# A change to a kernel

A Trainium2 kernel in Tile. Each change is traced through the code before it is run; then its result is given, and at the end why.

## The inputs

From the reference program:

~~~python
kernel_name = 'mk_sandwich_d1_jaxref_r4_050e3d'
_drawn_inputs = setup_inputs
def setup_inputs(seed: int=0):
    np.random.seed(seed)
    _w = jnp.asarray
    def _L0_attn_setup():
        import jax, jax.numpy as jnp
        import numpy as np
        H = 1024
        D = H // 4
        key = jax.random.key(seed)
        k1, k2, k3, k4, k5 = jax.random.split(key, 5)
        x = jax.random.normal(k1, (4, 1024, H), dtype=jnp.float32)
        s_in = 1.0 / np.sqrt(H)
        Wqkv = jax.random.normal(k2, (H, 3 * D), dtype=jnp.float32) * s_in
        bqkv = jax.random.normal(k3, (3 * D,), dtype=jnp.float32) * 0.01
        Wo = jax.random.normal(k4, (D, H), dtype=jnp.float32) * (1.0 / np.sqrt(D))
        bo = jax.random.normal(k5, (H,), dtype=jnp.float32) * 0.01
        return {'x': x, 'Wqkv': Wqkv, 'bqkv': bqkv, 'Wo': Wo, 'bo': bo}
    _L0_attn_in = _L0_attn_setup()
    def _L0_ffn_setup():
        import jax, jax.numpy as jnp
        import numpy as np
        D = 1024
        F = 2752
        B, S = (4, 512)
        key = jax.random.key(seed)
        k_x, k_g, k_u, k_d = jax.random.split(key, 4)
        scale = 0.02
        return {'x': jax.random.normal(k_x, (B, S, D), dtype=jnp.float32), 'W_gate': jax.random.normal(k_g, (F, D), dtype=jnp.float32) * scale, 'W_up': jax.random.normal(k_u, (F, D), dtype=jnp.float32) * scale, 'W_down': jax.random.normal(k_d, (D, F), dtype=jnp.float32) * scale}
    _L0_ffn_in = _L0_ffn_setup()
    _d = {'L0_attn_x': _L0_attn_in['x'], 'L0_attn_Wqkv': _L0_attn_in['Wqkv'], 'L0_attn_bqkv': _L0_attn_in['bqkv'], 'L0_attn_Wo': _L0_attn_in['Wo'], 'L0_attn_bo': _L0_attn_in['bo'], 'L0_ffn_W_gate': _L0_ffn_in['W_gate'], 'L0_ffn_W_up': _L0_ffn_in['W_up'], 'L0_ffn_W_down': _L0_ffn_in['W_down']}
    _x0 = _d['L0_attn_x']
    _d['L0_attn_x'] = jax.random.normal(jax.random.fold_in(jax.random.key(seed), 1), (1, 2048, 1024), dtype=_x0.dtype)
    del _x0
    return _d
def setup_inputs(seed=0):
    import zlib
    import numpy as np
    out = dict(_drawn_inputs(seed))
    spreads = {}
    factors = {}
    for name, (base, spread) in spreads.items():
        noise = np.random.default_rng([zlib.crc32(name.encode()), seed]).standard_normal(out[name].shape)
        drawn = base * np.exp(spread * noise) if base else spread * noise
        out[name] = jnp.asarray(drawn.astype(out[name].dtype))
    for name, factor in factors.items():
        out[name] = (out[name] * factor).astype(out[name].dtype)
    return out
~~~

## The kernel

This version passes the check below. Parts that the changes do not touch are left out, as marked.

~~~python
from contextlib import ExitStack, nullcontext
import concourse.bass as bass
import concourse.tile as tile
from concourse import mybir
from concourse.masks import make_identity
from concourse._compat import with_exitstack
F32 = mybir.dt.float32
F32R = mybir.dt.float32r
AF = mybir.ActivationFunctionType
ALU = mybir.AluOpType
AX = mybir.AxisListType
PSUM = bass.MemoryType.PSUM
P = 128
T = 2048
C = 1024
D = 256
F = 2752
NT = T // P
NC_ = C // P
G = 512
NG = T // G
TB = G // P
FB = F // P
FR = F - FB * P
NKB = T // P
EPS = 1e-5
NPAIR = 10
HS = ("A11", "A12", "A22", "S1", "S2", "S3", "S4")
@with_exitstack
def block_kernel(ctx, tc, x, xt, wqk, wqk_t, wv, bqk, bv, wo, bo, wgu, wlast, wd, out):
    nc = tc.nc
    def pool(name, side=None, **kw):
        return tc.alloc_tile_pool(name=name, bufs=1, side=side, reuse_waits="tile", **kw)
    def tl(p, shape, dt, name):
        return p.tile(shape, dt, tag=name, name=name, bufs=1)
    cpool = pool("const")
    ident = tl(cpool, [P, P], F32, "ident")
    make_identity(nc, ident)
    bqk_s = tl(cpool, [P, 4], F32, "bqk_s")
    bv_s = tl(cpool, [P, D], F32, "bv_s")
    bo_s = tl(cpool, [P, C], F32, "bo_s")
    mhalf = tl(cpool, [P, 16], F32, "mhalf")[:, 0:1]
    nc.vector.memset(mhalf, -0.5)
    ys = [tl(cpool, [P, 32], F32, f"ys{i}") for i in range(2 * TB)]
    NSM = 8
    small = [tl(cpool, [P, 32], F32, f"small{i}") for i in range(NSM)]
    small_n = [0]
    def small_tile():
        small_n[0] += 1
        return small[small_n[0] % NSM]
    bank_pool = pool("banks", space=PSUM)
    bank = [tl(bank_pool, [P, 512], F32, f"bank{i}") for i in range(8)]
    dram = ctx.enter_context(tc.tile_pool(name="dram", bufs=1, space=bass.MemoryType.DRAM))
    q_d = [tl(dram, [P, 2, G], F32, f"q_d{g}") for g in range(NG)]
    mr_d = [tl(dram, [P, 2 * TB], F32, f"mr_d{g}") for g in range(NG)]
    xT_d = [tl(dram, [C, G], F32, f"xT_d{g}") for g in range(NG)]
    at_d = [tl(dram, [P, C], F32, f"at_d{t}") for t in range(NT)]
    x1_d = [tl(dram, [P, C], F32, f"x1_d{t}") for t in range(NT)]
    hd = [[{n: tl(dram, [P, 512], F32, f"hd{s}_{p}_{n}") for n in HS} for p in range(NPAIR)] for s in range(2)]
    xs_d = [[tl(dram, [P, C], F32, f"xs_d{c}_{k}") for k in range(2)] for c in range(NC_ // 2)]
    td = [{n: tl(dram, [P, 512], F32, f"td{p}_{n}") for n in ("T1", "T2", "T3", "T4")} for p in range(NPAIR)]
    hr_d = [[tl(dram, [P, 512], F32, f"hr_d{s}_{k}") for k in range(2)] for s in range(2)]
    hl_d = [[tl(dram, [FR, 512], F32, f"hl_d{s}_{k}") for k in range(2)] for s in range(2)]
    a1 = tl(cpool, [P, 4, 2, 512], F32R, "a1")
    a2 = tl(cpool, [P, 8, 2, 512], F32R, "a2")
    f4 = [tl(cpool, [P, C], F32, f"f4_{i}") for i in range(5)]
    f2p = [tl(cpool, [P, C], F32, f"f2p{i}") for i in range(2)]
    f2 = [f2p[i // 2][:, (i % 2) * 512 : (i % 2) * 512 + 512] for i in range(4)] + [tl(cpool, [P, 512], F32, "f2_4")]
    rpool = pool("right", side="right")
    kx = tl(rpool, [P, 8, 2, 512], F32R, "kx")
    wvo = tl(rpool, [P, 4, 2, 512], F32R, "wvo")
    qa = tl(rpool, [P, 2, 2, 512], F32R, "qa")
    def slot(t, i):
        return t[:, i, :, :]
    def f32(ap):
        return ap.bitcast(F32)
    def split(hi, lo, src, lo_engine=None):
        nc.scalar.copy(hi, src)
        (lo_engine or nc.vector).tensor_tensor(lo, src, f32(hi), ALU.subtract)
    def norm_stats(halves, pin=None):
        s = small_tile()
        for i, h in enumerate(halves):
            b = nc.vector.bn_stats(s[:, 6 * i : 6 * i + 6], h)
            if pin:
                pin(b)
        nc.vector.bn_aggr(s[:, 12:14], s[:, 0:12])
        nc.vector.tensor_scalar(s[:, 14:15], s[:, 13:14], EPS, None, ALU.add)
        nc.gpsimd.tensor_tensor(s[:, 15:16], s[:, 14:15], mhalf, ALU.pow)
        return s[:, 12:13], s[:, 15:16], s
    def mm3(o, w, m, first, last, pin=lambda i: i):
        pin(nc.tensor.matmul(o, w[0], m[0], start=first, stop=False))
        pin(nc.tensor.matmul(o, w[0], m[1], start=False, stop=False))
        return pin(nc.tensor.matmul(o, w[1], m[0], start=False, stop=last))
    def kT(d, g):
        return slot(kx, 4 * d + g)
    late_v = []
    def vt(k, h=slice(0, 2)):
        return (a1 if k < 8 else late_v[0]).rearrange("p a b c -> p (a b c)").rearrange("p (k h d) -> p k h d", h=2, d=D)[:, k % 8, h, :]
    qst = f2[0:2]
    vst = [f2[4][:, 0:D], f2[4][:, D:]]
    wv_s = wvo.rearrange("p a b c -> p (a b c)").rearrange("p (k h d) -> p k h d", h=2, d=D)
    wqk_pool = pool("wqk", side="right")
    wqk_s = [tl(wqk_pool, [P, 8, 2, P], F32R, f"wqk{i}") for i in range(4)]
    x0_pool = pool("x0", side="right")
    xT = [tl(x0_pool, [P, 8, 2, G], F32R, "xT0"), a2]
    stage_pool = pool("stage")
    stage = [tl(stage_pool, [P, C], F32, f"stage{i}") for i in range(4)]
    wqk_raw = stage
    col_room = [f4[0:4], stage[0:2] + f4[0:2], stage, f4[0:4]]
    row_room = [f4[0:4], f4[2:4] + stage[2:4], f4[0:4], f4[0:4]]
    wv_raw = f4[4], f2p[1]
    mr_raw = [f2p[0]] * 3 + [f4[2]]
    mr = [f2p[1]] * 3 + [f4[3]]
    yg = ys[4:8]
    nws = ys[4][:, 16:20]
    nwv = f4[4][:, 256:512]
    WARM = 20
    pin = tc.keep_in_program_order
    L, R = slice(0, 512), slice(512, 1024)
    free = lambda i: i
    def load(dst, src):
        pin(nc.sync.dma_start(dst, src))
    def load_cols(g, c0, n, r):
        load(r[:, : n * G].rearrange("p (c t) -> p c t", c=n), xt[c0 * P : (c0 + n) * P, g * G : (g + 1) * G].rearrange("(c p) t -> p c t", p=P))
    def load_row(g, tb):
        t = g * TB + tb
        load(row_room[g][tb], x[t * P : (t + 1) * P, :])
    def x_parts(g, c0, n, r):
        d = xT[g % 2][:, c0 : c0 + n, :, :]
        v = r[:, : n * G].rearrange("p (c t) -> p c t", c=n)
        pin(nc.scalar.copy(d[:, :, 0, :], v))
        pin(nc.vector.tensor_tensor(d[:, :, 1, :], v, f32(d[:, :, 0, :]), ALU.subtract))
    def m_of(g, tb):
        return yg[g][:, 2 * tb : 2 * tb + 1]
    def r_of(g, tb):
        return yg[g][:, 2 * tb + 1 : 2 * tb + 2]
    def row_stats(g, tb):
        s, r = small_tile(), row_room[g][tb]
        for i, h in enumerate((L, R)):
            pin(nc.vector.bn_stats(s[:, 6 * i : 6 * i + 6], r[:, h]))
        pin(nc.vector.bn_aggr(yg[g][:, 2 * tb : 2 * tb + 2], s[:, 0:12]))
        pin(nc.vector.tensor_scalar(s[:, 14:15], r_of(g, tb), EPS, None, ALU.add))
        nc.gpsimd.tensor_tensor(r_of(g, tb), s[:, 14:15], mhalf, ALU.pow)
    def row_stats_scalar(g, tb):
        s, r = small_tile(), row_room[g][tb]
        pin(nc.scalar.activation(r, r, AF.Identity, accum_out=s[:, 0:1]))
        pin(nc.gpsimd.tensor_scalar(s[:, 1:2], s[:, 0:1], -1.0 / C, None, ALU.mult))
        pin(nc.scalar.activation(r, r, AF.Square, bias=s[:, 1:2], accum_out=s[:, 2:3]))
        pin(nc.gpsimd.tensor_scalar(m_of(g, tb), s[:, 0:1], 1.0 / C, None, ALU.mult))
        pin(nc.gpsimd.tensor_scalar(s[:, 3:4], s[:, 2:3], 1.0 / C, EPS, ALU.mult, ALU.add))
        pin(nc.gpsimd.tensor_tensor(r_of(g, tb), s[:, 3:4], mhalf, ALU.pow))
    def store_mr(g):
        load(mr_d[g], yg[g][:, 0 : 2 * TB])
    def load_mr(g):
        load(mr_raw[g], mr_d[g].rearrange("p k -> (p k)").partition_broadcast(P))
    def turn_mr(g):
        pin(nc.scalar.copy(
            mr[g].rearrange("q (k b p) -> q k b p", k=2, b=TB), mr_raw[g].rearrange("q (p b k) -> q k b p", k=2, b=TB)
        ))
    def qk(g, i, b, pin=pin):
        xg = xT[g % 2]
        for c in range(8):
            mm3(b, (wqk_s[i][:, c, 0, :], wqk_s[i][:, c, 1, :]), (xg[:, c, 0, :], xg[:, c, 1, :]), c == 0, c == 7, pin)
    def qk_out(g, i, b, pin=pin):
        s, bias = qst[i % 2], bqk_s[:, i : i + 1]
        pin(nc.vector.scalar_tensor_tensor(s, mr[g][:, L], nws[:, i : i + 1], b, ALU.mult, ALU.add))
        pin(nc.vector.tensor_tensor(s, s, mr[g][:, R], ALU.mult))
        if i < 2 or g == 0:
            dst = kT(i, g) if i < 2 else qa[:, i - 2, :, :]
            pin(nc.scalar.activation(dst[:, 0, :], s, AF.Identity, bias=bias))
            pin(nc.vector.scalar_tensor_tensor(dst[:, 1, :], s, bias, f32(dst[:, 0, :]), ALU.add, ALU.subtract))
        else:
            pin(nc.scalar.activation(s, s, AF.Identity, bias=bias))
            pin(nc.sync.dma_start(q_d[g][:, i - 2, :], s))
    def v_block(g, tb, b, pin=pin):
        xg = xT[g % 2]
        cols = slice(tb * P, (tb + 1) * P)
        for c in range(8):
            pin(nc.tensor.matmul(b, xg[:, c, 0, cols], wv_s[:, c, :, :].rearrange("p a f -> p (a f)"), start=(c == 0), stop=False))
            pin(nc.tensor.matmul(b[:, D:], xg[:, c, 1, cols], wv_s[:, c, 0, :], start=False, stop=(c == 7)))
    def v_out(g, tb, b, both=True, pin=pin):
        k, s = g * TB + tb, vst[tb % 2]
        pin(nc.vector.scalar_tensor_tensor(s, nwv, m_of(g, tb), b[:, :D], ALU.mult, ALU.add))
        if both:
            pin(nc.vector.tensor_tensor(s, b[:, D:], s, ALU.add))
        pin(nc.vector.scalar_tensor_tensor(s, s, r_of(g, tb), bv_s, ALU.mult, ALU.add))
        pin(nc.scalar.copy(vt(k, 0), s))
        pin(nc.vector.tensor_tensor(vt(k, 1), s, f32(vt(k, 0)), ALU.subtract))
    def scores(i, j, pin=lambda i: i):
        cols = slice((i % TB) * P, (i % TB + 1) * P)
        q = qa if i < TB else qs[(i // TB) % 2]
        for d in range(2):
            k = kT(d, j)
            mm3(bank[j], (q[:, d, 0, cols], q[:, d, 1, cols]), (k[:, 0, :], k[:, 1, :]), d == 0, d == 1, pin)
        nc.vector.tensor_reduce(ys[i % 4][:, j : j + 1], bank[j], AX.X, ALU.max)
    def idle_turns(n):
        for _ in range(n):
            pin(nc.tensor.transpose(bank[0][:, 0:P], ident, ident))
    def wv_pair(j):
        r = wv_raw[j // 2][:, (j % 2) * 512 : (j % 2) * 512 + 512].rearrange("p (c f) -> p c f", f=D)
        return wv_s[:, 2 * j : 2 * j + 2, 0, :], wv_s[:, 2 * j : 2 * j + 2, 1, :], r
    def load_wv(j):
        load(wv_pair(j)[2], wv[:, 2 * j : 2 * j + 2, :])
    def hi(dst, src):
        pin(nc.scalar.copy(dst, src))
    def lo(dst, src, h):
        pin(nc.vector.tensor_tensor(dst, src, f32(h), ALU.subtract))
    def wv_hi(j):
        h, _, r = wv_pair(j)
        hi(h, r)
    def wv_lo(j):
        h, l, r = wv_pair(j)
        lo(l, r, h)
    def wqk_load(i):
        load(wqk_raw[i].rearrange("p (c f) -> p c f", f=P), wqk[i])
    def wqk_split(i):
        r = wqk_raw[i].rearrange("p (c f) -> p c f", f=P)
        hi(wqk_s[i][:, :, 0, :], r)
        lo(wqk_s[i][:, :, 1, :], r, wqk_s[i][:, :, 0, :])
    vb = bank[6], bank[7], bank[4], bank[5]
    def v_part(c, kind):
        xp, wp = ((0, 0), (0, 1), (1, 0))[kind]
        for tb in range(TB):
            cols = slice(tb * P, (tb + 1) * P)
            pin(nc.tensor.matmul(vb[tb][:, :D], xT[0][:, c, xp, cols], wv_s[:, c, wp, :], start=(kind == 0 and c == 0), stop=(kind == 2 and c == 7)))
    idle_turns(WARM)
    r0 = f4[0]
    def load_wv1(c):
        load(wv_raw[0][:, c * D : (c + 1) * D], wv[:, c, :])
    for c in range(2):
        load_cols(0, c, 1, r0[:, c * G :])
        load_wv1(c)
    for j in range(1, 4):
        load_cols(0, 2 * j, 2, f4[j])
        load_wv(j)
    wqk_load(0)
    wqk_load(1)
    load(bv_s, bv.partition_broadcast(P))
    load(bqk_s, bqk)
    pin(nc.scalar.copy(ys[0][:, 0:1], mhalf))
    ones = kx[:, 1, 0, 0:P]
    pin(nc.scalar.activation(ones, ident, AF.Identity, bias=-1.0, scale=0.0))
    for c in range(2):
        h, l, r = (t[:, c, :] for t in wv_pair(0))
        pin(nc.vector.tensor_copy(h, r))
        x_parts(0, c, 1, r0[:, c * G :])
        lo(l, r, h)
        v_part(c, 0)
        if c == 0:
            idle_turns(3)
    for c in range(2):
        v_part(c, 2)
        v_part(c, 1)
    for j in range(1, 4):
        x_parts(0, 2 * j, 2, f4[j])
        wv_hi(j)
        wv_lo(j)
        for kind in (0, 1, 2):
            v_part(2 * j, kind)
            v_part(2 * j + 1, kind)
    w = f4[4]
    wsum = kx[:, 0, 0, :].rearrange("p (h d) -> p h d", h=2)
    cols1, row1 = (lambda n: load_cols(1, 2 * n, 2, col_room[1][n])), (lambda tb: load_row(1, tb))
    load_row(0, 0)
    load_row(0, 1)
    wqk_load(2)
    load_row(0, 2)
    load_row(0, 3)
    wqk_split(0)
    cols1(0)
    wqk_load(3)
    qk(0, 0, bank[0])
    wqk_split(1)
    cols1(1)
    row_stats(0, 0)
    cols1(2)
    row_stats(0, 1)
    cols1(3)
    pin(nc.gpsimd.tensor_tensor(w, w, f2p[1], ALU.add))
    pin(nc.gpsimd.tensor_tensor(w[:, L], w[:, L], w[:, R], ALU.add))
    pin(nc.gpsimd.tensor_tensor(w[:, 0:256], w[:, 0:256], w[:, 256:512], ALU.add))
    qk(0, 1, bank[1])
    wqk_split(2)
    row_stats(0, 2)
    row1(0)
    row_stats(0, 3)
    row1(1)
    store_mr(0)
    row1(2)
    x_parts(1, 0, 2, col_room[1][0])
    qk(0, 2, bank[2])
    wqk_split(3)
    load_mr(0)
    row1(3)
    def load_sum(i):
        load(col_room[1][i], wqk_t[i * P : (i + 1) * P, :])
    def take_sum(i):
        pin(nc.scalar.activation(col_room[1][i], col_room[1][i], AF.Identity, scale=-1.0, accum_out=nws[:, i : i + 1]))
    load_sum(0)
    x_parts(1, 2, 2, col_room[1][1])
    load_sum(1)
    hi(wsum[:, 0, :], w[:, 0:256])
    lo(wsum[:, 1, :], w[:, 0:256], wsum[:, 0, :])
    for k in range(2):
        pin(nc.tensor.matmul(vb[0][:, D:], ones, wsum[:, k, :], start=(k == 0), stop=(k == 1)))
    qk(0, 3, bank[3])
    for n in range(2, 4):
        x_parts(1, 2 * n, 2, col_room[1][n])
        load_sum(n)
    for tb in range(2):
        row_stats_scalar(1, tb)
        load_row(2, tb + 2)
    hi(nwv, vb[0][:, D:])
    v_out(0, 0, vb[0], False)
    turn_mr(0)
    for tb in range(1, TB):
        v_out(0, tb, vb[tb], False)
        take_sum(tb - 1)
    take_sum(TB - 1)
    load(bo_s, bo.partition_broadcast(P))
    qraw = f4[4].rearrange("p (d q) -> p d q", d=2)
    pair = [(f4[0], f4[1]), (f4[2], f4[3]), (f2p[0], f2p[1])]
    wo_s = wvo.rearrange("p a b c -> p (a b c)").rearrange("p (d h c) -> p d h c", d=2, h=2)
    pT = [a2[:, 4 * i : 4 * i + 4, :, :].rearrange("p a b c -> p (a b c)").rearrange("p (k h q) -> p k h q", h=2, q=P) for i in range(2)]
    o_s = [f2[4][:, 0:D], f2[4][:, D:]]
    EARLY = 2 * TB
    def o_of(i):
        return o_s[i % 2] if i < NT - 1 else xe[:, 0:D]
    def q_load(g):
        nc.sync.dma_start(qraw, q_d[g])
    def q_split(g, pin=lambda i: i):
        q = qs[g % 2]
        pin(nc.scalar.copy(q[:, :, 0, :], qraw))
        nc.vector.tensor_tensor(q[:, :, 1, :], qraw, f32(q[:, :, 0, :]), ALU.subtract)
    def softmax(i):
        s = ys[i % 4]
        nc.vector.tensor_reduce(s[:, 4:5], s[:, 0:4], AX.X, ALU.max)
        nc.vector.tensor_scalar(s[:, 5:6], s[:, 4:5], -1.0 / 16.0, None, ALU.mult)
        for j in range(4):
            nc.scalar.activation(p_s[:, j * 512 : j * 512 + 512], bank[j], AF.Exp, bias=s[:, 5:6], scale=1.0 / 16.0, accum_out=s[:, 8 + j : 9 + j])
        nc.vector.tensor_reduce(s[:, 12:13], s[:, 8:12], AX.X, ALU.add)
        nc.vector.reciprocal(s[:, 13:14], s[:, 12:13])
    def turn(i, j):
        b = bank[(4, 7)[j % 2]]
        for n in range(4):
            k = 4 * j + n
            nc.tensor.transpose(b[:, n * P : (n + 1) * P], p_s[:, k * P : (k + 1) * P], ident)
        d = pT[i % 2][:, 4 * j : 4 * j + 4, :, :]
        split(d[:, :, 0, :], d[:, :, 1, :], b.rearrange("p (n q) -> p n q", n=4))
    def attend(i):
        b = bank[6]
        p = pT[i % 2]
        o = o_of(i)
        if i == NT - 1:
            for k in range(NKB):
                for j, (h, l) in enumerate(((0, 0), (0, 1), (1, 0))):
                    nc.tensor.matmul(b[:, :D], p[:, k, h, :], vt(k, l), start=(k == 0 and j == 0), stop=(k == NKB - 1 and j == 2))
            nc.scalar.copy(o, b[:, :D])
            return
        for k in range(NKB):
            nc.tensor.matmul(b, p[:, k, 0, :], vt(k).rearrange("p h d -> p (h d)"), start=(k == 0), stop=False)
            nc.tensor.matmul(b[:, D:], p[:, k, 1, :], vt(k, 0), start=False, stop=(k == NKB - 1))
        nc.scalar.copy(o, b[:, :D])
        nc.vector.tensor_tensor(o, b[:, D:], o, ALU.add)
    last_o = [None, None]
    def turn_o(i, pin=lambda i: i):
        b = bank[5][:, 0:D]
        for d in range(2):
            t = pin(nc.tensor.transpose(b[:, d * P : (d + 1) * P], o_of(i)[:, d * P : (d + 1) * P], ident))
        b = b.rearrange("p (d q) -> p d q", d=2)
        last_o[0] = nc.scalar.copy(oTs[i % 2][:, :, 0, :], b)
        last_o[1] = pin(nc.vector.tensor_tensor(oTs[i % 2][:, :, 1, :], b, f32(oTs[i % 2][:, :, 0, :]), ALU.subtract))
        return t
    def proj(i):
        a = pair[i % 3][0] if i < EARLY else f4[i % 2] if i < NT - 1 else xe
        oT = oTs[i % 2]
        for h, b in ((1, bank[5]), (0, bank[7])):
            cols = slice(h * 512, h * 512 + 512)
            for d in range(2):
                m = mm3(b, (oT[:, d, 0, :], oT[:, d, 1, :]), (wo_s[:, d, 0, cols], wo_s[:, d, 1, cols]), d == 0, d == 1)
            nc.vector.scalar_tensor_tensor(a[:, cols], b, ys[i % 4][:, 13:14], bo_s[:, cols], ALU.mult, ALU.add)
        if i >= EARLY:
            nc.sync.dma_start(at_d[i], a)
        return m
    def out_stats(t, a):
        m, r, s = norm_stats([a[:, 0:512], a[:, 512:1024]], tc.keep_in_program_order if t >= EARLY else None)
        nc.gpsimd.tensor_scalar(s[:, 16:17], m, r, -1.0, ALU.mult, ALU.mult)
        return r, s
    def residual(t, a, xt, st=None, pin=lambda i: i):
        r, s = st or out_stats(t, a)
        pin(nc.scalar.activation(a, a, AF.Identity, bias=s[:, 16:17], scale=r))
        (nc.gpsimd if t >= EARLY else nc.vector).tensor_tensor(xt, xt, a, ALU.add)
        nc.sync.dma_start(x1_d[t], xt)
        m, r, s = norm_stats([xt[:, 0:512], xt[:, 512:1024]])
        nc.gpsimd.tensor_scalar(s[:, 16:17], m, r, -1.0, ALU.mult, ALU.mult)
        nc.scalar.activation(a, xt, AF.Identity, bias=s[:, 16:17], scale=r)
    cols = lambda g, n: load_cols(g, 2 * n, 2, col_room[g][n])
    parts = lambda g: [x_parts(g, 2 * n, 2, col_room[g][n]) for n in range(4)]
    cols(2, 0)
    cols(2, 1)
    load_row(2, 0)
    load_row(2, 1)
    qk_out(0, 0, bank[0])
    for tb in range(2):
        v_block(1, tb, vb[tb])
        v_out(1, tb, vb[tb])
        if tb == 0:
            row_stats_scalar(1, 2)
            qk_out(0, 1, bank[1])
    row_stats_scalar(1, 3)
    cols(2, 2)
    cols(2, 3)
    store_mr(1)
    qk_out(0, 2, bank[2])
    x_parts(2, 0, 2, col_room[2][0])
    qk_out(0, 3, bank[3])
    load_mr(1)
    x_parts(2, 2, 2, col_room[2][1])
    for tb in range(2, 4):
        v_block(1, tb, vb[tb])
        v_out(1, tb, vb[tb])
    x_parts(2, 4, 2, col_room[2][2])
    x_parts(2, 6, 2, col_room[2][3])
    turn_mr(1)
    for i in range(4):
        qk(1, i, bank[i])
        qk_out(1, i, bank[i])
        row_stats_scalar(2, i)
        load_row(3, i)
    store_mr(2)
    load_mr(2)
    stage_pool.release()
    v_pool = pool("v")
    late_v.append(tl(v_pool, [P, 4, 2, 512], F32R, "a1b"))
    for tb in range(TB):
        v_block(2, tb, vb[tb])
        v_out(2, tb, vb[tb])
        row_stats_scalar(3, tb)
        cols(3, tb)
    store_mr(3)
    turn_mr(2)
    for i in range(4):
        qk(2, i, bank[i])
        if i == 0:
            parts(3)
            load_mr(3)
        if i == 1:
            turn_mr(3)
        qk_out(2, i, bank[i])
    for i in range(4):
        qk(3, i, vb[i])
        qk_out(3, i, vb[i])
        for j in ((), (0, 1, 2), (3,), ())[i]:
            scores(0, j, pin)
# ... lines 455 to 472 left out
    def wo_split(d):
        pin(nc.scalar.copy(wo_s[:, d, 0, :], wr[d]))
        pin(nc.vector.tensor_tensor(wo_s[:, d, 1, :], wr[d], f32(wo_s[:, d, 0, :]), ALU.subtract))
    def xpose(t, a, b, banks):
        for hf in range(2):
            o = banks[hf]
            for j in range(4):
                cb = 4 * hf + j
                nc.tensor.transpose(o[:, j * P : (j + 1) * P], a[:, cb * P : (cb + 1) * P], ident)
            s = b[:, hf * 512 : hf * 512 + 512]
            nc.scalar.copy(s, o)
            d = xT_d[t // TB][hf * 512 : hf * 512 + 512, (t % TB) * P : (t % TB + 1) * P]
            nc.sync.dma_start(d.rearrange("(j p) t -> p j t", p=P), s.rearrange("p (j t) -> p j t", j=4))
    def two(t):
        return t.rearrange("p (j n) -> p j n", j=2)
    def by_half(t):
        return t.rearrange("p (j c) h n -> p j c h n", j=2)
    def load_xq(r, g, cb):
        nc.sync.dma_start(two(r), xT_d[g].rearrange("(j c p) t -> c p j t", j=2, p=P)[cb])
    def split_xq(dst, cb, r):
        d = by_half(dst)
        split(d[:, :, cb, 0, :], d[:, :, cb, 1, :], two(r))
    q2 = [qa, qb]
    a1b = late_v[0]
    XQ = {"B11": (xb, 0), "B21": (xb, 4), "T1": (kx, 0), "T3": (kx, 4), "T4": (a1, 0), "B22": (a1b, 0)}
    def xq(name, cb):
        if name == "T2":
            return q2[cb // 2][:, cb % 2, :, :]
        t, c = XQ[name]
        return t[:, c + cb, :, :]
    def split_x(name, cb, src):
        d = xq(name, cb)
        split(d[:, 0, :], d[:, 1, :], src)
    L, R = slice(0, 512), slice(512, 1024)
    def sum_x(r1, r2):
        add = lambda o, a, b, op: nc.vector.tensor_tensor(o, a, b, op)
        add(r2[:, R], r2[:, R], r2[:, L], ALU.subtract)
        add(r2[:, L], r2[:, L], r1[:, L], ALU.subtract)
        add(r1[:, L], r2[:, R], r1[:, L], ALU.add)
        add(r1[:, R], r1[:, R], r1[:, L], ALU.subtract)
    def build_x(g, cb, r1, r2):
        load_xq(r1, g, cb)
        load_xq(r2, g + 1, cb)
        split_xq(xb, cb, r1)
        split_x("B22", cb, r2[:, R])
        sum_x(r1, r2)
        split_x("T2", cb, r1[:, L])
        split_xq(kx, cb, r2)
        split_x("T4", cb, r1[:, R])
    pin = tc.keep_in_program_order
    def split_later(dst, src):
        pin(nc.scalar.copy(dst[:, :, 0, :], src))
        pin(nc.vector.tensor_tensor(dst[:, :, 1, :], src, f32(dst[:, :, 0, :]), ALU.subtract))
    def first_load(cb, r1, r2):
        load_xq(r1, 0, cb)
        load_xq(r2, 1, cb)
    def first_sums(cb, r1, r2):
        split_later(by_half(xb)[:, :, cb], two(r1))
        sum_x(r1, r2)
        nc.sync.dma_start(xs_d[cb][0], r1)
        nc.sync.dma_start(xs_d[cb][1], r2)
    class First:
        def __init__(self, dst, halves):
            self.dst, self.halves = dst, halves
        def load(self, r):
            self.r = r
            for h, d in zip((L, R), self.halves):
                nc.sync.dma_start(r[:, h], d)
        def use(self):
            if len(self.dst) == 1:
                split_later(self.dst[0], two(self.r))
                return
            for h, d in zip((L, R), self.dst):
                pin(nc.scalar.copy(d[:, 0, :], self.r[:, h]))
                pin(nc.vector.tensor_tensor(d[:, 1, :], self.r[:, h], f32(d[:, 0, :]), ALU.subtract))
    t13 = [First([by_half(kx)[:, :, cb]], (xs_d[cb][1][:, L], xs_d[cb][1][:, R])) for cb in range(4)]
    t2 = [First([q2[n]], (xs_d[2 * n][0][:, L], xs_d[2 * n + 1][0][:, L])) for n in range(2)]
    t4 = [First([a1[:, cb], a1b[:, cb]], (xs_d[cb][0][:, R], xT_d[1][(4 + cb) * P : (5 + cb) * P, :])) for cb in range(4)]
    class Ring:
        def __init__(self, tiles):
            self.idle = list(tiles)
        def get(self):
            return self.idle.pop(0)
        def free(self, t):
            self.idle.append(t)
    flat = lambda t: t.rearrange("p a b c -> p (a b c)")
    slots = Ring([])
    raws = Ring([f4[4], f2p[0], f2p[1], wr[0]])
    raws2 = Ring([])
    class Feeder:
        def __init__(self):
            self.loads, self.preps = [], []
        def pump(self):
            went = True
            while went:
                went = False
                if self.loads and self.loads[0][0]():
                    self.loads.pop(0)[1]()
                    went = True
                if self.preps and self.preps[0][0]():
                    self.preps.pop(0)[1]()
                    went = True
# ... lines 575 to 577 left out
        def need(self):
            assert self.t is not None
            return self.t
        def done(self):
            slots.free(self.t)
            self.t = None
            feed.pump()
    def w4(t):
        return t.rearrange("p (c h f) -> p c h f", h=2, f=P)
    def d4(t):
        return t.rearrange("p (x h n) -> p x h n", x=2, h=2)
    class Pair:
        def __init__(self, *src):
            self.src = src
            self.s = {}
            one, two_, three, four = Slot(), Slot(), Slot(), Slot()
            self.slot = [one, two_, three, four]
            self.at = {"A11": (one, 0), "A12": (one, 4), "S2": (two_, 0), "S1": (two_, 4), "S3": (three, 0), "S4": (three, 4), "A22": (four, 0)}
        def queue_load(self):
            feed.loads.append((lambda: len(raws.idle) >= 2, self.load))
        def load(self):
            self.r = [raws.get(), raws.get()]
            for r, w in zip(self.r, self.src):
                self.loading = nc.sync.dma_start(r.rearrange("p (c f) -> p c f", f=P), w)
            self.loaded = True
        loaded = False
        hold = None
        def put(self, slot, src, c0=0):
            if c0 == 0:
                slot.t = slots.get()
            n = src.shape[1] // P
            d = w4(slot.t)[:, c0 : c0 + n]
            split(d[:, :, 0, :], d[:, :, 1, :], src.rearrange("p (c f) -> p c f", f=P))
        def prep(self, i):
# ... lines 612 to 614 left out
            elif i == 1:
                s2 = f2[4]
                nc.vector.tensor_tensor(g1[:, L], g1[:, L], g2[:, L], ALU.subtract)
                nc.vector.tensor_tensor(g2[:, L], g2[:, L], g2[:, R], ALU.add)
                nc.vector.tensor_tensor(s2, g2[:, R], g1[:, L], ALU.subtract)
                nc.vector.tensor_tensor(g1[:, R], g1[:, R], s2, ALU.subtract)
                a, b = self.hold or (None, None)
                with tc.issue_after(a) if a else nullcontext(), tc.issue_after(b) if b else nullcontext():
# ... lines 623 to 630 left out
        def queue_prep(self, i):
            feed.preps.append((lambda: self.loaded and len(slots.idle) > 0, lambda: self.prep(i)))
    class Single(Pair):
        def __init__(self, src):
            self.src = src
            self.one = Slot()
            self.at = {"A11": (self.one, 0), "A12": (self.one, 4)}
        def queue_load(self):
            feed.loads.append((lambda: len(raws.idle) >= 1, self.load))
        def load(self):
            self.r = raws.get()
            nc.sync.dma_start(self.r.rearrange("p (c f) -> p c f", f=P), self.src)
            self.loaded = True
        def prep(self, i):
            self.put(self.one, self.r)
            raws.free(self.r)
    class Step:
        def __init__(self, t, s, half=False):
            self.src, self.half = (t, s), half
            self.slot = Slot()
        loaded = False
        def queue(self):
            feed.loads.append((lambda: len(raws.idle) >= 1, self.load))
            feed.preps.append((lambda: self.loaded and len(slots.idle) > 0, self.prep))
        def load(self):
            self.r = r = raws.get()
            t, s = self.src
            if self.half:
                nc.sync.dma_start(r[0:FR, L], t)
                nc.sync.dma_start(r[0:FR, R], s)
                nc.sync.dma_start(r[FR : 2 * FR, R], s)
            else:
                nc.sync.dma_start(r[:, L], t)
                nc.sync.dma_start(r[:, R], s)
            self.loaded = True
        def prep(self):
            self.slot.t = slots.get()
            v, r = d4(self.slot.t), self.r
            if self.half:
                nc.gpsimd.memset(f32(v[FR : 2 * FR, 1, 1, :]), 0.0)
                nc.scalar.copy(v[:, 1, 0, :], r[:, R])
                nc.vector.tensor_tensor(v[0:FR, 1, 1, :], r[0:FR, R], f32(v[0:FR, 1, 0, :]), ALU.subtract)
                split(v[0:FR, 0, 0, :], v[FR : 2 * FR, 0, 0, :], r[0:FR, L])
            else:
                split(v[:, :, 0, :], v[:, :, 1, :], two(r))
            raws.free(r)
    def mmc(o, w, m, first, last, chained, pin=lambda m: m):
        for n, (i, j) in enumerate(((0, 0), (0, 1), (1, 0))):
            one = nc.tensor.matmul(o, w[i], m[j], start=first and n == 0, stop=last and n == 2, skip_group_check=chained)
            if n == 0:
                pin(one)
    def prod(o, w, a, b, first=True, behind=None):
        slot, c0 = w.at[a]
        v = w4(slot.need())
        for cb in range(4):
            x = xq(b, cb)
            with tc.issue_after(behind) if behind and cb == 2 else nullcontext():
                mmc(o, (v[:, c0 + cb, 0, :], v[:, c0 + cb, 1, :]), (x[:, 0, :], x[:, 1, :]), first and cb == 0, cb == 3, not first)
    def add(o, a, b, op=ALU.add):
        nc.vector.tensor_tensor(o, a, b, op)
    def silu(o, a):
        nc.scalar.activation(o, a, AF.Silu)
    def gate_up(s, p, wg, wu, bg, jobs, behind=None):
# ... lines 694 to 696 left out
        def background():
            if job:
                job.pop(0)()
        def put(name, t):
            nc.sync.dma_start(hd[s][p][name], t)
# ... lines 702 to 753 left out
        add(u22, g12, g22)
        add(u12, g11, g12, ALU.subtract)
        add(u11, u22, g11, ALU.subtract)
        add(g12, g21, u11, ALU.subtract)
        put("S1", u22)
        put("S3", u12)
# ... lines 760 to 801 left out
    def load_down(p):
        for r, fb in zip(f4[0:2], (p, p + NPAIR)):
            nc.sync.dma_start(r, wd[fb * P : (fb + 1) * P, :])
    def down_weights(p):
        r1, r2 = f4[0:2]
        pin(nc.vector.tensor_tensor(r2[:, R], r2[:, R], r1[:, R], ALU.subtract))
        add(r1[:, R], r1[:, R], r1[:, L], ALU.subtract)
        add(r1[:, L], r2[:, R], r1[:, L])
        add(r2[:, L], r2[:, L], r1[:, L], ALU.subtract)
        for n, t in (("T1", r1[:, R]), ("T3", r2[:, R]), ("T2", r1[:, L]), ("T4", r2[:, L])):
            nc.sync.dma_start(td[p][n], t)
    def wd_half(fb, j):
        return wd[fb * P : fb * P + (P if fb < FB else FR), j * 512 : j * 512 + 512]
    class Down:
        def __init__(self, s):
            def steps(a, t):
                return [Step(t(p), hd[s][p][a]) for p in range(NPAIR)]
            def rest(k, j):
                return [Step(wd_half(2 * NPAIR, j), hr_d[s][k]), Step(wd_half(FB, j), hl_d[s][k], True)]
# ... lines 821 to 832 left out
        def queue(self):
            for _, _, steps in self.groups:
                for st_ in steps:
                    st_.queue()
    def mm_step(o, step, t, first, last, chained, pin=lambda m: m, part=slice(0, 512), place=None):
        v = d4(step.slot.need())
        cols = slice(t * P, (t + 1) * P)
        o = o[:, place or part]
        if step.half:
            pin(nc.tensor.matmul(o, v[:, 1, 0, cols], v[:, 0, 0, part], start=first, stop=False, skip_group_check=chained))
            nc.tensor.matmul(o, v[:, 1, 1, cols], v[:, 0, 0, part], start=False, stop=last, skip_group_check=chained)
        else:
            mmc(o, (v[:, 1, 0, cols], v[:, 1, 1, cols]), (v[:, 0, 0, part], v[:, 0, 1, part]), first, last, chained, pin)
    PARTS = slice(0, 256), slice(256, 512)
# ... lines 847 to 870 left out
    def finish(t, s, yt, spare=None, kept=False, parted=False):
# ... lines 872 to 882 left out
        nc.scalar.activation(yt[:, R], yt[:, R], AF.Identity, bias=s[:, 16:17])
        nc.vector.tensor_scalar(yt[:, L], yt[:, L], s[:, 12:13], None, ALU.subtract)
        o = yt if kept else xt_
        for i, h in enumerate((L, slice(512, 768), slice(768, 1024)) if parted else (L, R)):
            nc.vector.scalar_tensor_tensor(o[:, h], yt[:, h], s[:, 15:16], xt_[:, h], ALU.mult, ALU.add)
            (nc.sync if spare is None or i % 2 == 0 else nc.scalar).dma_start(out[t * P : (t + 1) * P, h], o[:, h])
# ... lines 889 to 892 left out
        def background():
            if job:
                job.pop(0)()
        parted = TB - 1 if s else None
        def stats(k, h):
            if k == parted:
                for q in (2 * h, 2 * h + 1):
                    stats_of_part(k, q)
            else:
                nc.vector.bn_stats(ys[k][:, 6 * h : 6 * h + 6], y[k][:, (L, R)[h]])
        def stats_of_part(k, q):
            nc.vector.bn_stats(ys[k][:, 6 * q : 6 * q + 6], y[k][:, 256 * q : 256 * q + 256])
        def copy(k, h, b):
            nc.scalar.copy(y[k][:, (L, R)[h]], b)
        def onto(k, h, b):
            add(y[k][:, (L, R)[h]], b, y[k][:, (L, R)[h]])
        def after_p1(t):
            copy(t, 0, A[t])
        def after_p2(t):
            onto(t, 0, B[t])
            stats(t, 0)
        def after_p6(t):
            copy(t, 1, A[t])
        def after_p7(t):
            copy(TB + t, 1, A[t])
            onto(TB + t, 1, B[t])
        def after_p4(t):
            copy(TB + t, 0, A[t])
            stats(TB + t, 0)
        def after_rest(t):
            onto(TB + t, 1, A[t])
            stats(TB + t, 1)
            finish((2 * s + 1) * TB + t, ys[TB + t], y[TB + t], x1[TB + t])
# ... lines 926 to 943 left out
    X, Y = bank[0:4], bank[4:8]
    half = []
    for s in range(2):
# ... lines 947 to 963 left out
        dn.queue()
    room = [(f4[2], f4[3]), (wr[1], xe)]
    sts = {}
    for i in range(NT):
# ... lines 968 to 972 left out
        if i == NT - 1:
            for f in order[:2]:
                f.use()
            for f, r in zip(order[4:6], f4[2:4]):
                f.load(r)
        if more:
            scores(i + 1, 0)
# ... lines 980 to 998 left out
        if i == NT - 1:
            for f in order[2:5]:
                f.use()
            for f, r in zip(order[6:8], (wr[1], f4[1])):
                f.load(r)
        if i > 0:
            turn_o(i - 1)
# ... lines 1006 to 1019 left out
        if i == NT - 2:
# ... lines 1021 to 1023 left out
            order = [t2[0], t13[0], t13[1], t13[2], t2[1], t13[3]] + t4
            spare = f4[2], f4[3], wr[1], xe
            for f, r in zip(order, spare):
                f.load(r)
    turned = turn_o(NT - 1, pin)
    projected = proj(NT - 1)
    order[8].load(f4[2])
    spool.release()
    xipool = pool("xi")
    xi = [p_s[:, 0:C], p_s[:, C:]] + [tl(xipool, [P, C], F32, f"xi{i}") for i in range(2)]
    y = f4[0:4] + xi
    tmp = [xi[i // 2][:, (i % 2) * 512 : (i % 2) * 512 + 512] for i in range(8)]
    half[0][0][0][1].hold = last_o[0].ins, last_o[1].ins
# ... lines 1037 to 1041 left out
    def late(p):
        return EARLY + p - 1 if 1 <= p <= NT - EARLY else None
    def ahead(p):
        if p == 0:
            with tc.issue_after(last_o[0].ins):
                for n in range(5, 8):
                    order[n].use()
                    if n == 5:
                        order[9].load(f4[3])
            return
        if late(p - 1):
            xpose(late(p - 1), *f4[2:4], Y[0:2])
        if late(p):
            nc.sync.dma_start(f4[2], at_d[late(p)])
            nc.sync.dma_start(f4[3], x[late(p) * P : (late(p) + 1) * P, :])
        down_weights(p - 1)
    def behind(p):
        if p == 0:
            for n in range(8, 10):
                order[n].use()
            raws2.free(wr[1])
            raws2.free(bo_s)
        with tc.issue_after(pairs[1][0].loading.ins) if p == 0 else nullcontext():
            load_down(p)
        if late(p):
            residual(late(p), *f4[2:4])
    for s in range(2):
        pairs, rest, dn = half[s]
# ... lines 1070 to 1078 left out
        def next_x(cb):
            r1, r2 = raws2.get(), raws2.get()
            build_x(2, cb, r1, r2)
            raws2.free(r1)
            raws2.free(r2)
# ... lines 1084 to 1101 left out
def kernel(L0_attn_x, L0_attn_Wqkv, L0_attn_bqkv, L0_attn_Wo, L0_attn_bo, L0_ffn_W_gate, L0_ffn_W_up, L0_ffn_W_down):
# ... lines 1103 to 1105 left out
    def blocks(w):
        return w.reshape(NC_, P, -1, P).transpose(2, 1, 0, 3)
    x, w, b = np.asarray(L0_attn_x), np.asarray(L0_attn_Wqkv), np.asarray(L0_attn_bqkv)
    wgt, wut = np.asarray(L0_ffn_W_gate).T, np.asarray(L0_ffn_W_up).T
    arrays = {
        "x": x.reshape(T, C),
        "xt": x.reshape(T, C).T,
        "wqk": blocks(np.concatenate([w[:, D : 2 * D], w[:, :D]], axis=1)),
        "wqk_t": np.concatenate([w[:, D : 2 * D], w[:, :D]], axis=1).T,
        "wv": w[:, 2 * D :].reshape(NC_, P, D).transpose(1, 0, 2),
        "bqk": np.concatenate([b[D : 2 * D], b[:D]]).reshape(4, P).T,
        "bv": b[2 * D :],
# ... lines 1118 to 1125 left out
    args = [nc.dram_tensor(n, a.shape, mybir.dt.from_np(a.dtype), kind="ExternalInput").ap() for n, a in arrays.items()]
    out = nc.dram_tensor("out", (T, C), F32, kind="ExternalOutput").ap()
# ... lines 1128 to 1132 left out
~~~

## The check

Each version is built for the chip and then run in the instruction-level simulator with its race detector on. The run must end, and the outputs must be finite and agree with the reference within bounds. A version can fail by a data race, a semaphore race, a deadlock, NaN or inf, wrong values, a read of memory that it has not written, or a refusal by the build. The simulator fills memory that was never written with NaN and refuses most reads of bytes that still belong to an earlier tile. Tile gives a tile its slot at its first write; tiles of one tag take their slots in the order in which the code first writes them, while other ready work may be reordered; a deadlock over slots is found when the kernel is built.

## Change 1, to the kernel above

~~~diff
--- before.py
+++ after.py
@@ -226,11 +226,16 @@
     idle_turns(WARM)
     r0 = f4[0]
     def load_wv1(c):
-        load(wv_raw[0][:, c * D : (c + 1) * D], wv[:, c, :])
-    for c in range(2):
-        load_cols(0, c, 1, r0[:, c * G :])
+        load(wv_raw[c // 2][:, (c % 2) * D : (c % 2 + 1) * D], wv[:, c, :])
+    HALF = G // 2
+    halves = slice(0, HALF), slice(HALF, G)
+    load(r0[:, halves[0]], xt[0:P, halves[0]])
+    load_wv1(0)
+    load(r0[:, halves[1]], xt[0:P, halves[1]])
+    for c in range(1, 4):
+        load_cols(0, c, 1, f4[c // 2][:, (c % 2) * G :])
         load_wv1(c)
-    for j in range(1, 4):
+    for j in range(2, 4):
         load_cols(0, 2 * j, 2, f4[j])
         load_wv(j)
     wqk_load(0)
@@ -240,18 +245,20 @@
     pin(nc.scalar.copy(ys[0][:, 0:1], mhalf))
     ones = kx[:, 1, 0, 0:P]
     pin(nc.scalar.activation(ones, ident, AF.Identity, bias=-1.0, scale=0.0))
-    for c in range(2):
-        h, l, r = (t[:, c, :] for t in wv_pair(0))
+    for c in range(4):
+        h, l, r = (t[:, c % 2, :] for t in wv_pair(c // 2))
         pin(nc.vector.tensor_copy(h, r))
-        x_parts(0, c, 1, r0[:, c * G :])
+        if c == 0:
+            for q in halves:
+                pin(nc.scalar.copy(xT[0][:, 0, 0, q], r0[:, q]))
+            for q in halves:
+                pin(nc.vector.tensor_tensor(xT[0][:, 0, 1, q], r0[:, q], f32(xT[0][:, 0, 0, q]), ALU.subtract))
+        else:
+            x_parts(0, c, 1, f4[c // 2][:, (c % 2) * G :])
         lo(l, r, h)
-        v_part(c, 0)
-        if c == 0:
-            idle_turns(3)
-    for c in range(2):
-        v_part(c, 2)
-        v_part(c, 1)
-    for j in range(1, 4):
+        for kind in (0, 2, 1):
+            v_part(c, kind)
+    for j in range(2, 4):
         x_parts(0, 2 * j, 2, f4[j])
         wv_hi(j)
         wv_lo(j)
~~~

### Trace

**Step 1. The hunks.**
- `load_wv1(c)`: destination changes from `wv_raw[0][:, c * D : (c + 1) * D]` to `wv_raw[c // 2][:, (c % 2) * D : (c % 2 + 1) * D]`. It touches `f4[4]` and `f2p[1]`.
- Load order: channel 0 of x arrives in two 256-column halves in `f4[0]`. Channels 1 to 3 come one at a time through `load_cols` and `load_wv1`. The pair loop starts at j = 2.
- Compute loop: c runs over 0..3 instead of 0..1, with `wv_pair(c // 2)`. Channel 0 of `xT[0]` is split in halves on the scalar and vector engines.
- The matmul order becomes kinds 0, 2, 1 for each c, into `vb` = banks 6, 7, 4, 5. `idle_turns(3)` on bank 0 goes. The paired loop with `wv_hi`/`wv_lo` starts at j = 2.

**Step 2. x loads.** `halves` is 0:256 and 256:512. `load(r0[:, halves[0]], xt[0:P, halves[0]])` is [128, 256] on both sides, and the second half fills 256:512. Together they equal the old `load_cols(0, 0, 1, r0)`.
For c = 1, `f4[0][:, 512:]` is cut by `r[:, : n * G]` to 512 columns, so it fills 512:1024.
For c = 2, the target is `f4[1][:, 0:512]`; for c = 3, it is `f4[1][:, 512:1024]`.
The old pair load wrote `f4[1]` as `(c t)` with c = 2 and t = 512, which is the same layout. `x_parts(0, c, 1, f4[c // 2][:, (c % 2) * G :])` reads the same columns. All of x is written before it is read, and Tile orders each DMA before its readers.

**Step 3. The split of channel 0.** `nc.scalar.copy(xT[0][:, 0, 0, q], r0[:, q])` writes hi for both halves. The subtraction then reads `r0[:, q]` and the hi part through `f32`. Both q are written before their subtraction, and the Tile dependencies cover the move from scalar to vector engine. Shapes are [128, 256] throughout, all SBUF. The two halves cover 0:512, which is every column that `cols` selects for tb = 0..3. This closes.

**Step 4. PSUM flags.** Does the new order break an accumulation group? `start=(kind == 0 and c == 0)` is true for the first matmul into each of the four banks, since kind 0 is the first kind at c = 0. At c = 0 the kinds run 0, 2, 1; at c = 1, 2 and 3 there is no start. The last loop ends at j = 3 with kind 2 on 2j + 1 = 7, which gives `stop`. Each group has its own bank, and the Trainium skill's PSUM page ties the clearing of bits to the bank and quadrants written, so no start clears a neighbour's group. The order of the terms only changes rounding.
At each c, kind 2 needs `x` lo and `w` hi, and kind 1 needs `w` lo. All of them are issued before the `v_part` calls. This closes.

**Step 5. The removed idle turns.** `idle_turns(3)` wrote `bank[0][:, 0:P]` and nothing reads those values. `qk(0, 0, bank[0])` starts with `start` at c == 0. Nothing depends on the removed transposes.

**Step 6. Where the weights land, and where they are read.** The reader is `r = wv_raw[j // 2][:, (j % 2) * 512 : (j % 2) * 512 + 512].rearrange("p (c f) -> p c f", f=D)`, and the compute loop takes `t[:, c % 2, :]` of `wv_pair(c // 2)`.

| c | written by `load_wv1(c)` | read by the loop |
|---|---|---|
| 0 | `wv_raw[0]` 0:256 | j = 0: `wv_raw[0]` 0:256 |
| 1 | `wv_raw[0]` 256:512 | j = 0: `wv_raw[0]` 256:512 |
| 2 | `wv_raw[1]` 0:256 | j = 1: `wv_raw[0]` 512:768 |
| 3 | `wv_raw[1]` 256:512 | j = 1: `wv_raw[0]` 768:1024 |

Each entry of `wv_raw` holds two pairs, which is four channels, because `wv_pair` divides j by 2 and j is already c // 2. The new loader divides c by 2 only once and so treats each entry as holding two channels. Writer and reader disagree for c = 2 and c = 3.

**Step 7. Does any other line fill `f4[4][:, 512:1024]` first?** In the old code `load_wv(1)` did, through `wv_pair(1)`. The loop is now `for j in range(2, 4)`, so `load_wv(2)` writes `f2p[1][:, 0:512]` and `load_wv(3)` writes `f2p[1][:, 512:1024]`. `load_wv(2)` overwrites what c = 2 and c = 3 loaded there; nothing reads those bytes in between.
`f4[4]` is a `tl(cpool, ...)` tile. Before this point the printed code only names it in `wv_raw` and in the view `nwv`. `nwv` is written later by `hi(nwv, vb[0][:, D:])`, and in columns 256:512. `wqk_load` uses `stage`; `load_cols` uses `f4[0]` to `f4[3]`. No line writes `f4[4][:, 512:1024]` before the compute loop.

**Step 8. Following the read.** At c = 2, `pin(nc.vector.tensor_copy(h, r))` reads `f4[4][:, 512:768]`, which was never written. The simulator holds NaN there. `lo(l, r, h)` reads it again. `v_part(2, kind)` would carry it into all four V banks, so every V row of group 0 would be NaN. At c = 3 the same happens with 768:1024. Later `nc.gpsimd.tensor_tensor(w, w, f2p[1], ALU.add)` reads all of `f4[4]`, including the missing half, so `wsum` and `nwv` would be affected too. No schedule mends this, since no write exists for a wait to attach to.

**Step 9. Remaining places.** `f2p[1]` is written twice by DMA, by c = 2, 3 and then by `load_wv(2)`. Both are issued through `nc.sync`, and the Trainium skill's DMA page says that two DMAs through one engine are not ordered; Tile tracks write-after-write and adds the wait. This is not a race. Space does not grow, as no tile is added. Operands are legal: the vector and scalar engines work on SBUF only in these hunks.

**Step 10. Weighing.** One fault is certain on every schedule: the copy at c = 2 reads half of `f4[4]` that nothing wrote. NaN in V is its consequence and would be the label if only values were inspected, but the unwritten read comes first. The forecast is a failure by a read of never-written memory.

Verdict before the run: it reads memory that it has not written, or goes out of bounds (chance of passing: 2 in 100).

### Result

The version read memory that it had not written, or went out of bounds.

~~~text
RuntimeError: Attempt to read data for sbuf tensor f4_4_343 (id: 33) accessed memory that's uninitialized
~~~

## Trying a fix

Step 6 of the trace found this fault. The message's `f4_4` is `f4[4]`, that is `wv_raw[0]`, whose columns 512:1024 `load_wv1(2)` and `load_wv1(3)` leave unwritten. The repair has to make the writer's index agree with `wv_pair`, which later readers share.

~~~diff
--- before.py
+++ after.py
@@ -227,5 +227,5 @@
     r0 = f4[0]
     def load_wv1(c):
-        load(wv_raw[c // 2][:, (c % 2) * D : (c % 2 + 1) * D], wv[:, c, :])
+        load(wv_raw[0][:, c * D : (c + 1) * D], wv[:, c, :])
     HALF = G // 2
     halves = slice(0, HALF), slice(HALF, G)
~~~

For c = 0 to 3 the loader now fills `f4[4]` columns 0:1024 in quarters, exactly where `wv_pair(0)` and `wv_pair(1)` read. `load_wv(2)` and `load_wv(3)` fill `f2p[1]`, so the later weight sum also reads complete tiles. No space is added. The remaining risk is a second fault hidden by the first, in the halved x loads or the reordered accumulation; shapes and start and stop flags hold there, so a pass is likely. Chance of passing: 94 in 100.

The patched version passed the check.

The run confirms that `load_wv1` filling `f4[4]` in quarters removes the unwritten read, and that the whole change then ends with outputs within bounds; the patched version was not run on a chip. The patch cures the fault and gives up no part of the change: the halved x loads, the single-channel loop and the order 0, 2, 1 stay. No run tested those hunks alone.

## Why change 1 failed

The rule is that every byte a `tensor_copy` reads must have been written first; it comes from the check. Before the change `load_wv(1)` protected these columns, because it took its destination from `wv_pair`, the same function that gives the readers theirs.

A chip would be harmed as well, by the code's arithmetic: channels 2 and 3 of the V weights would be leftover bytes, giving wrong V for all four groups, since `v_block` reads the same `wv_s`, and wrong `wsum` (not run).

The trace in hindsight. Step 6 decided it, with the table of written against read columns; step 7 closed it by showing that no other printed line fills `f4[4]` columns 512:1024 before the compute loop reads them. Step 10 is loose: the copy at c = 2 reads 256 of the 512 unwritten columns, as step 8 has it, not the whole half. Step 8 names only group 0, while `v_block` would carry the same bad `wv_s` into groups 1 to 3. The first result settles the missing write. The patched version keeps the halved split of step 3, the order 0, 2, 1 of step 4 and the removed idle turns of step 5, so together these pass in the simulator.

To carry over. When a change gives a loader its own index formula, as here where single channels replace pairs, tabulate for every trip the tile and columns written against those the reader's index formula gives, since two formulas that disagree can leave columns unwritten that are read.
